# A change to a kernel

A Trainium2 kernel in raw Bass. Each change is traced through the code before it is run; then its result is given, and at the end why.

## The inputs

From the reference program:

~~~python
kernel_name = 'mk_xattn_ffn_d1_seqx_r4_6f6e0c'
~~~

The reference program's inputs, by name, type and shape:

~~~text
x: float32 [8, 512, 512]
ctx_512: float32 [8, 1601, 128]
L0_xattn_Wq: float32 [512, 512]
L0_xattn_Wkv_expand: float32 [1024, 128]
L0_xattn_Wout: float32 [512, 512]
L0_ffn_router_w: float32 [4096, 512]
L0_ffn_router_b: float32 [4096]
L0_ffn_expert_w: float32 [8, 512, 512]
L0_ffn_expert_b: float32 [8, 512]
~~~

## The kernel

This version passes the check below. Parts that the changes do not touch are left out, as marked.

~~~python
from contextlib import ExitStack
import concourse.bass as bass
from concourse import mybir
ALU = mybir.AluOpType
ACT = mybir.ActivationFunctionType
F32 = mybir.dt.float32
F32R = mybir.dt.float32r
BF16 = mybir.dt.bfloat16
AX_X = mybir.AxisListType.X
P = 128
B, S, H = 8, 512, 512
NH, HD = 16, 32
KC = H // P
QB = S // P
HC = P // HD
NE, O = 8, 512
# ... lines 17 to 24 left out
STACK_DMAS = 3 * HC // 2
# ... lines 26 to 28 left out
def build(nc, x, ctxT, wqT, wkvT, woT, routerT, router_b, expertT, expert_b, out):
    ctx = ExitStack()
    with ctx:
# ... lines 32 to 48 left out
        ident = keep("ident", [P, P], F32)
# ... lines 50 to 57 left out
        half = keep("half", [P, 1], F32)
# ... lines 59 to 63 left out
        wq_h = att("wq_h", [P, KC, H], F32R)
        wq_l = att("wq_l", [P, KC, H], F32R)
        wkv_h = att("wkv_h", [P, 2 * H], F32R)
        wkv_l = att("wkv_l", [P, 2 * H], F32R)
        xt = att("xt", [P, QB, H], F32)
# ... lines 69 to 76 left out
        QH, QL, KH, KL = range(4)
        qk_st = [att(f"qk_st{i}", [P, 2, HC, S], F32R) for i in range(KC)]
# ... lines 79 to 94 left out
        wo_h = att("wo_h", [P, KC, H], F32R)
        wo_l = att("wo_l", [P, KC, H], F32R)
# ... lines 97 to 106 left out
        wq_raw = raw("wq_raw", [P, KC, H], F32)
        wkv_raw = raw("wkv_raw", [P, 2 * H], F32)
        wo_raw = raw("wo_raw", [P, KC, H], F32)
# ... lines 110 to 118 left out
        EARLY = 3
# ... lines 120 to 136 left out
        second = ffn("second", [P, O], F32)
# ... lines 138 to 150 left out
        x1 = nc.dram_tensor("x1", [NT * P, H], F32, kind="Internal").ap()
        lg_all = nc.dram_tensor("lg_all", [NT * P, ND * O], F32, kind="Internal").ap()
        w_fix = nc.dram_tensor("w_fix", [NE, H, O], F32, kind="Internal").ap()
# ... lines 154 to 156 left out
        hT_all = nc.dram_tensor("hT_all", [NT * P, 2 * H], F32, kind="Internal").ap()
        pairs = [ctx.enter_context(nc.psum_tensor(f"pair{i}", [P, 2, 512], F32)) for i in range(2)]
        ps = [ctx.enter_context(nc.psum_tensor(f"ps{i}", [P, 512], F32)) for i in range(4, 8)]
        s_ps = pairs[0]
        e_ps = pairs[1]
        j_ps = ps[2:4]
        o_ps = ps[0]
        d_ps = ps[1]
        r_ps = d_ps[0:HC * QB, 0:P]
        last_o_ps, last_d_ps = j_ps
        first_x_ps = (j_ps[0], j_ps[1], o_ps, d_ps)
        first_k_ps, first_q_ps = e_ps[:, 0, :], e_ps[:, 1, :]
        l_ps = [pairs[i // 2][:, i % 2, :] for i in range(4)]
        h_ps = ps[0]
# ... lines 171 to 177 stand in the diff
            ew_hi ew_lo hT_out0 hT_out1 xe_in0 xe_in1 hT_in0 hT_in1
            y_mm acc y_out
        """.split()
# ... lines 181 to 183 left out
        def some(value):
            return not isinstance(value, int) or value > 0
# ... lines 186 to 192 left out
        PER_EXPERT = 3
# ... lines 194 to 197 left out
        ROUTED = (NT - 1 - FIRST_POST) * PER_ROUTE
# ... lines 199 to 207 left out
        def expert_pieces(t):
            if t == 0:
                return []
            first = ROUTED + (t - 1) * PER_EXPERT
            return [divmod(w, PIECES) for w in range(first, min(first + PER_EXPERT, FINISHING))]
        def last_sum(i):
            return xr[:, i, :] if i < 2 else o_sb[i - 1][:]
        def f32(ap):
            return ap.bitcast(F32)
        def three(pe, dst, lh, ll, rh, rl, start, stop):
            pe.matmul(dst, lh, rh, start=start, stop=False)
            pe.matmul(dst, lh, rl, start=False, stop=False)
            return pe.matmul(dst, ll, rh, start=False, stop=stop)
# ... lines 221 to 230 left out
        LAST = 7
        QUERY = {0: 0, 2: 1, 3: 2, 4: 3}
        VALUE = {0: 0, 2: 1, 3: 2, 4: 3}
# ... lines 234 to 239 stand in the diff
        INVERTED = 2
        REFINED = 3
        SCALED = 4
# ... lines 243 to 249 left out
        OUT_FIRST = ((1, 0), (1, 6), (2, 3), (3, 0))
        OUT_FIRST_LAST = ((1, 0), (1, 4), (2, 0), (2, 4))
        def key_rest(c):
# ... lines 253 to 259 stand in the diff
        def out_block(c, v, last):
            for i, (c0, v0) in enumerate(OUT_FIRST_LAST if last else OUT_FIRST):
                chunk = (c - c0) * UNITS + v - v0
# ... lines 263 to 270 left out
        NORMED = {"ln": "xn_ok", "ln2": "hn_ok"}
        def over_batches(eng, body, epilogue):
            body(0, True, True, True)
            with eng.Fori(1, B - 2) as b:
# ... lines 275 to 280 left out
        def raw_router(k):
            return routerT[:, k + 1, :].rearrange("(c p) o -> p c o", p=P)
        def spread(rows):
# ... lines 284 to 313 stand in the diff
                sp.wait_ge(s["nm_lo"], n + 1)
                for k, part in enumerate((nm_h, nm_l)):
# ... lines 316 to 328 stand in the diff
                sp.wait_ge(s["xT_mm"], b * QB)
                sp.dma_start(xt[:], tokens(x, b)).then_inc(s["x_in"], 16)
            def block(ap, b, i):
# ... lines 332 to 340 left out
            def body(b, first, more, further):
                for c in range(KC):
# ... lines 343 to 350 left out
                    if not first:
# ... lines 352 to 365 left out
                    if more or c == 0:
                        stack(n + AHEAD, (c + AHEAD) % KC)
                    if c == 0 and further:
                        load_x(b + 2)
                    if first and c == 1:
# ... lines 371 to 376 left out
            def load_corrections(c):
                sp.wait_ge(s["shifted"], (NB - KC + c) * UNITS)
                rows, base, ks, done = ((rows_e, base_e, slice(0, EARLY), s["base_in"]) if c == 2 else
                                        (rows_l, base_l, slice(EARLY, ND), s["late_in"]))
                if c == 2:
                    sp.dma_start(base[:], RAW_BASE).then_inc(done, 16)
                sp.dma_start(rows[:, :, 1, :], spread(rows_less[ks, :])).then_inc(done, 16)
                sp.dma_start(rows[0:1, :, 0, :], rows_bias[ks, :].rearrange("k o -> () k o")).then_inc(done, 16)
                if c == 3:
                    sp.wait_ge(s["summed"], NB - 1)
                    sp.dma_start(base[:], RAW_BASE).then_inc(done, 16)
            def load_block(t, i):
                sp.dma_start(xb[i][:], x1[bass.ds(t * P, P), :]).then_inc(s[f"xb_in{i}"], 16)
            def epilogue():
                sp.wait_ge(s["shifted"], NB * UNITS)
# ... lines 392 to 398 left out
                sp.wait_ge(s["pv"], (NB - 1) * QB + 1)
# ... lines 400 to 406 left out
            def pass_on(i):
                sp.wait_ge(s["hT_mm"], i + 1)
                load_block(i + 2, i % 2)
                sp.wait_ge(s["hT_hi"], i + 1)
# ... lines 411 to 418 stand in the diff
            sp.dma_start(bias_base[0:ND, :], router_b[0:1, :].broadcast_to([ND, O])).then_inc(s["prep_in"], 16)
            sp.dma_start(neg_expert[0:NE, :], expertT[0, :, :]).then_inc(s["prep_in"], 16)
            rows(0, 0)
            stack(2, 2)
# ... lines 423 to 504 left out
        def _(pe):
# ... lines 506 to 509 left out
            def norm_turn(g, i, bank):
                pe.wait_ge(s["xn_ok"], g + 1)
# ... lines 512 to 514 left out
            def queries(n, c, k, bank=j_ps[1]):
                if c == 0 and k == 0:
                    pe.wait_ge(s["xT_hi"], n + QB)
                    pe.wait_ge(s["xT_lo"], n + QB)
                cols = slice(c * P, (c + 1) * P)
                mm = three(pe, bank[:], wq_h[:, k, cols], wq_l[:, k, cols], xnT_h[:, k, :], xnT_l[:, k, :],
                           k == 0, k == KC - 1)
                if k == KC - 1:
                    mm.then_inc(s["q_mm"], 1)
            def keys(c, b, bank):
                if c == 0:
                    pe.wait_ge(s["ctx_split"], (b + 1) * 2)
                cols = slice(c * P, (c + 1) * P)
                three(pe, bank[:], wkv_h[:, cols], wkv_l[:, cols], ctx_h[:], ctx_l[:], True, True)\
                    .then_inc(s["k_mm"], 1)
            def values(kb, bank=j_ps[0]):
                rows = slice(kb * P, (kb + 1) * P)
                three(pe, bank[:], ctx_h[:, rows], ctx_l[:, rows], wkv_h[:, H:2 * H], wkv_l[:, H:2 * H],
                      True, True)\
                    .then_inc(s["v_mm"], 1)
# ... lines 535 to 540 left out
            def scores(n, c, v, heads=(0, 1), mask=False):
                u = n * UNITS + v
                i, pair = block_of(v), v % 2
                w = (i + 1) * P
                if v < 2 and 0 in heads:
                    wait_stacked(pe, n, pair)
                for j in heads:
                    hh = 2 * pair + j
                    if some(2 * u - 1):
                        pe.wait_ge(s["negmax"], 2 * u - 1 + j)
                    mm = pe.matmul(s_ps[:, j, 0:w], qk_st[c][0:STACK, 0, hh, i * P:w], qk_st[c][0:STACK, 1, hh, 0:w],
                                   start=True, stop=not mask)
                    if not mask:
                        mm.then_inc(s["scores"], 1)
                if mask:
                    for j in heads:
                        pe.matmul(s_ps[:, j, i * P:w], ident_r[:], mask_r[:], start=False, stop=True)\
                            .then_inc(s["scores"], 1)
            def turn_maxima(n, c):
                pe.wait_ge(s["negmax"], (n + 1) * UNITS * 2)
                if some(n - 1):
                    pe.wait_ge(s["refined"], 2 * (n - 1))
                pe.transpose(r_ps, nmax[:, c % 2, :], ident[:]).then_inc(s["turned"], 1)
            def shifted_scores(n, c, v, final=False):
                u = n * UNITS + v
                dst = s_ps if final and v % 2 else e_ps
                kb, pair = v // 2, v % 2
                w = S - kb * P
                if v == 0:
                    pe.wait_ge(s["rows_in"], (n + 1) * (16 * SHIFT_ROWS))
                if final and v:
                    if v >= 2:
                        pe.wait_ge(s["exps"], u - 1)
                elif some(u):
                    pe.wait_ge(s["exps"], u)
                for j in range(2):
                    hh = 2 * pair + j
# ... lines 578 to 582 left out
                mm.then_inc(s["shifted"], 1)
            def values_of(n, c, b, kb):
                pe.wait_ge(s["causal"], n * UNITS + 2 * kb + 2)
                pe.wait_ge(s["v_ok"], b * QB + kb + 1)
# ... lines 587 to 594 left out
                if kb > 0:
                    mm.then_inc(s["pv"], 1)
            def first_sums(n, turned):
                if turned:
                    pe.wait_ge(s["nm_hi"], n + 2)
                    pe.wait_ge(s["nm_lo"], n + 2)
                for hh in range(HC):
                    mm = pe.matmul(d_ps[hh * HD:(hh + 1) * HD, 0:P], ones[:], pT[0][:, hh, 0:P],
                                   start=True, stop=True, tile_position=(0, hh * HD), skip_group_check=True)
                mm.then_inc(s["pv"], 1)
            def other_sums(n):
                pe.wait_ge(s["added"], (n + 1) * ADDS)
                for hh in range(HC):
                    mm = pe.matmul(d_ps[hh * HD:(hh + 1) * HD, P:S], ones[:], acc[:, hh, :],
                                   start=True, stop=True, tile_position=(0, hh * HD), skip_group_check=True)
                mm.then_inc(s["summed"], 1)
            def last_group(kb):
                n, c, b = NB - 1, KC - 1, B - 1
                pe.wait_ge(s["exps"], n * UNITS + 2 * kb + 2)
                if kb == 0:
                    pe.wait_ge(s["x1_ok"], b * QB)
                    freed("Q", n)
                for hh in range(HC):
                    h = c * HC + hh
                    pe.matmul(last_o_ps[hh * HD:(hh + 1) * HD, kb * P:S], v_sb[:, kb, h * HD:(h + 1) * HD],
                              pT[kb][:, hh, :], start=(kb == 0), stop=(kb == QB - 1),
                              tile_position=(0, hh * HD), skip_group_check=True)
                for hh in range(HC):
                    mm = pe.matmul(last_d_ps[hh * HD:(hh + 1) * HD, kb * P:S], ones[:], pT[kb][:, hh, :],
                                   start=(kb == 0), stop=(kb == QB - 1), tile_position=(0, hh * HD),
                                   skip_group_check=True)
                mm.then_inc(s["summed" if kb == QB - 1 else "pv"], 1)
# ... lines 627 to 630 left out
            def first_scores(v):
                i, pair = block_of(v), v % 2
                dst = e_ps if pair else s_ps
                w = (i + 1) * P
                if v < 2:
                    wait_stacked(pe, 0, pair)
                else:
                    pe.wait_ge(s["negmax"], 2 * v - 2)
                for j in range(2):
                    hh = 2 * pair + j
                    pe.matmul(dst[:, j, 0:w], qk_st[0][0:STACK, 0, hh, i * P:w], qk_st[0][0:STACK, 1, hh, 0:w],
                              start=True, stop=False)
                for j in range(2):
# ... lines 644 to 656 stand in the diff
                for k in range(KC):
                    pe.matmul(first_q_ps[:, part], wq_h[:, k, CHUNK0], xnT_h[:, k, part], start=(half + k == 0), stop=False,
                              skip_group_check=True)
                    pe.matmul(first_q_ps[:, part], wq_h[:, k, CHUNK0], xnT_l[:, k, part], start=False, stop=False,
                              skip_group_check=True)
            pe.wait_ge(s["wq0_lo"], 1)
            for k in range(KC):
                mm = pe.matmul(first_q_ps, wq_l[:, k, CHUNK0], xnT_h[:, k, :], start=False, stop=(k == KC - 1),
                               skip_group_check=True)
            mm.then_inc(s["q_mm"], 1)
            keys(1, 0, j_ps[0])
            pe.wait_ge(s["wq1_hi"], 1)
            pe.wait_ge(s["wq1_lo"], 1)
            for k in range(KC):
                queries(1, 1, k)
            freed("K", 1)
            keys(2, 0, j_ps[0])
            pe.wait_ge(s["wv_hi"], 1)
            pe.wait_ge(s["wv_lo"], 1)
            values(0, o_ps)
            values(1, d_ps)
# ... lines 678 to 705 stand in the diff
                def take(bank, task, k):
                    freed(*held[bank])
                    held[bank] = (task, k)
                for c in range(KC):
# ... lines 710 to 716 left out
                        if chunk == 0:
                            take(out_bank(i, last), "WO", (b - 1) * QB + i)
                        project_out(b - 1, i, chunk, out_bank(i, last))
# ... lines 720 to 725 stand in the diff
                        shifted_scores(n, c, v, final)
                        g, vv = target(c, v - 1)
                        if not masked((c if v else c - 1) % KC, (v - 1) % UNITS, last) and (more or c + g < KC):
                            scores(n + g, (c + g) % KC, vv, (1,))
                        if c == 0 and v in VALUE and not first:
                            take(0, "V", b * QB + VALUE[v])
                            values(VALUE[v])
                        if v in QUERY and ahead:
                            if QUERY[v] == 0:
                                take(1, "Q", n + AHEAD)
                            queries(n + AHEAD, (c + AHEAD) % KC, QUERY[v])
                        if v == SUMMED and not (first and c == 0):
# ... lines 738 to 740 left out
                        if v == key_step(c) and ahead:
                            take(key_bank(c), "K", n + AHEAD)
                            keys((c + AHEAD) % KC, b if c == 0 else b + 1, j_ps[key_bank(c)])
# ... lines 744 to 753 left out
                        if more or c + g < KC:
                            if masked(c, v, last):
                                scores(n + g, (c + g) % KC, vv, mask=True)
                            else:
                                scores(n + g, (c + g) % KC, vv, (0,))
                        if v == TURN and (more or c < KC - 1):
                            turn_maxima(n + 1, c + 1)
            def epilogue():
                last_group(QB - 1)
                pe.wait_ge(s["exps"], NB * UNITS)
# ... lines 764 to 813 left out
            def route(t, i, more):
                pe.wait_ge(s["hT_hi"], t + 1)
                pe.wait_ge(s["hT_lo"], t + 1)
                for k in range(ND):
                    if k != 3 and some(t * ND + (k - 3 if k > 3 else k - 2)):
                        pe.wait_ge(s["lg_ok"], t * ND + (k - 3 if k > 3 else k - 2))
                    bank = l_ps[k % 4]
# ... lines 821 to 828 left out
            with pe.Fori(2, NT // 2 - 1) as pair:
                t = pair * 2
# ... lines 831 to 834 left out
            def experts(t, i, pair, loading):
                pe.wait_ge(s[f"hT_in{i}"], (pair + 1) * 16)
# ... lines 837 to 850 left out
            with pe.Fori(1, NT // 2 - 1) as pair:
                for i in range(2):
                    experts(pair * 2 + i, i, pair, False)
# ... lines 854 to 856 left out
        def _(act):
            def load_router(k):
                if k == 0:
                    act.wait_ge(s["q_mm"], NB)
                    act.wait_ge(s["k_mm"], NB)
                    act.wait_ge(s["v_mm"], B * QB)
                act.dma_start(w_raw[:, k], raw_router(k)).then_inc(s[f"fix{k}_in"], 16)
            def hi_router(k):
                if k == 0:
                    for pair in range(2):
                        wait_stacked(act, NB - 1, pair)
                act.wait_ge(s["fw_fix"], (k + 1) * FIXES)
                act.activation(w_h[:, k], w_raw[:, k], ACT.Copy).then_inc(s["fw_hi"], 1)
            def hi_weight(dst, src, loaded, done):
                act.wait_ge(s[loaded], 16)
                act.activation(dst, src, ACT.Copy).then_inc(s[done], 1)
            def turned_tokens(g, i, bank):
                act.wait_ge(s["xT_mm"], g + 1)
                act.activation(xnT_h[:, :, i * P:(i + 1) * P], bank[:].rearrange("p (k q) -> p k q", k=KC), ACT.Copy)\
                    .then_inc(s["xT_hi"], 1)
# ... lines 877 to 887 stand in the diff
                act.wait_ge(s["turned"], n + 1)
                if some(n * (16 * SHIFT_ROWS)):
                    act.wait_ge(s["rows_in"], n * (16 * SHIFT_ROWS))
                act.activation(nm_h[0:HC * QB, :], r_ps, ACT.Copy).then_inc(s["nm_hi"], 1)
# ... lines 892 to 896 left out
            def inverse(n, c, totals=d_ps):
                act.wait_ge(s["summed"], n + 1)
# ... lines 899 to 904 left out
                act.wait_ge(s["logs"], n + 1)
                act.activation(o[:], o[:], ACT.Exp, bias=zero[:], scale=-1.0).then_inc(s["recips"], 1)
            def norm_tokens(g, i):
# ... lines 908 to 921 stand in the diff
            act.wait_ge(s["ctx_in"], 16)
            act.activation(ctx_h[:], ctx_raw[:], ACT.Copy).then_inc(s["ctx_split"], 1)
            hi_weight(wkv_h[:, KEYS], wkv_raw[:, KEYS], "wk_in", "wk_hi")
            hi_weight(wq_h[:, :, CHUNK0], wq_raw[:, :, CHUNK0], "wq0_in", "wq0_hi")
# ... lines 926 to 953 stand in the diff
                for c in range(KC):
                    n = b * KC + c
                    ahead = more or c == 0
# ... lines 957 to 962 stand in the diff
                            act.wait_ge(s["pv"], (n - 1) * QB + kb + 1)
                            act.wait_ge(s["added"], (n - 1) * ADDS + max(v - 1, v % 2 + 1))
                        act.activation(pT[kb][:, pair:pair + 2, :], src[:, :, 0:S - kb * P], ACT.Exp, bias=zero[:])\
                            .then_inc(s["exps"], 1)
                        if c == 0 and v in VALUE and not first:
                            kv = VALUE[v]
                            act.wait_ge(s["v_mm"], b * QB + kv + 1)
                            if some(b):
                                act.wait_ge(s["pv"], (b * KC - 1) * QB + kv + 1)
                            act.activation(v_sb[:, kv, :], j_ps[0][:], ACT.Copy).then_inc(s["v_ok"], 1)
                        if QUERY.get(v) == KC - 1 and ahead:
                            hi_of(n + AHEAD, QH, "q", j_ps[1])
                        if c == 0 and more:
                            for i in TURNED.get(v, ()):
                                turned_tokens((b + 1) * QB + i, i, j_ps[1 - i % 2])
                        if v == key_step(c) and ahead:
                            hi_of(n + AHEAD, KH, "k", j_ps[key_bank(c)])
# ... lines 980 to 982 left out
                        if (c, v) in split and not (first and c == 0):
                            d = split[c, v]
                            if first:
                                act.wait_ge(s["prep_out"], PREPARED)
                            hi_outputs(n - c + d, d % KC, b if d >= 0 else b - 1)
                        if v == INVERTED and not (first and c == 0):
                            inverse(n - 1, (c - 1) % KC)
                        if last and (c, v) in FIXED:
                            load_router(FIXED.index((c, v)))
                        if (c, v) in NORMALISED and further:
                            i = NORMALISED.index((c, v))
                            norm_tokens((b + 2) * QB + i, i)
# ... lines 995 to 1044 left out
            def tanh_gap(t):
# ... lines 1046 to 1053 left out
                act.activation(w2[:], w2[:], ACT.Identity, scale=-0.5, bias=half[:]).then_inc(s["w2_ok"], 1)
# ... lines 1055 to 1064 left out
            def copy_logits(t, k):
                act.wait_ge(s["lg_mm"], t * ND + k + 1)
                if t < NT - 2:
# ... lines 1068 to 1071 left out
                    dst = ev_c[:] if k == 6 else (ev_a, ev_b)[k // 3][:, k % 3, :]
                else:
# ... lines 1074 to 1083 left out
                    dst = (ev_a[:, 0, :], ev_a[:, 1, :], ev_a[:, 2, :], ev_d[:, 0, :], ev_d[:, 1, :], ev_c[:],
                           ev_a[:, 0, :])[k]
                act.activation(dst, l_ps[k % 4], ACT.Copy).then_inc(s["lg_ok"], 1)
# ... lines 1087 to 1168 left out
        def _(dve):
            def statistics(g, slot, src, name):
                dve.bn_stats(stats[:, slot, :], src).then_inc(s[name + "_st"], 1)
# ... lines 1172 to 1174 left out
                    dve.wait_ge(s[NORMED[name]], g + 1 - SLOTS[name])
                dve.memset(turn[:], 0.0)
                dve.bn_aggr(moments[:, slot, :], stats[:, slot, :]).then_inc(s[name + "_var"], 1)
            def normed(g, slot, src, dst, name, ok):
# ... lines 1179 to 1187 stand in the diff
                elif i == 0:
                    dve.wait_ge(s["x_in"], (b + 1) * 16)
                statistics(b * QB + i, i, xt[:, i, :], "ln")
                mean_variance(b * QB + i, i, "ln")
            def norm_block(i):
                normed(i, i, xt[:, i, :], xt[:, i, :], "ln", "xn_ok")
            def turned_tokens(g, i, bank):
                dve.wait_ge(s["xT_hi"], g + 1)
                cols = slice(i * P, (i + 1) * P)
                dve.tensor_tensor(xnT_l[:, :, cols], bank[:].rearrange("p (k q) -> p k q", k=KC),
                                  f32(xnT_h[:, :, cols]), ALU.subtract).then_inc(s["xT_lo"], 1)
            def lo_of(n, part, name, bank):
                dve.wait_ge(s[name + "_hi"], n + 1)
                full, heads = bank, heads_of(n)
                hi = f32(heads[:, part - 1])
                if name == "q":
                    dve.scalar_tensor_tensor(heads[:, part], full[:], SCALE, hi, ALU.mult, ALU.subtract)\
                        .then_inc(s["q_lo"], 1)
                else:
                    dve.tensor_tensor(heads[:, part], full[:], hi, ALU.subtract).then_inc(s["k_lo"], 1)
            def maxima(n, c, v, mask=False):
                u = n * UNITS + v
                i, pair = block_of(v), v % 2
                if v == 0 and some(n - 1):
                    dve.wait_ge(s["turned"], n - 1)
                if mask:
                    at = 2 * pair * QB + i
                    dve.wait_ge(s["scores"], 2 * u + 2)
                    dve.tensor_reduce(nmax[:, c % 2, at:at + QB + 1:QB], s_ps[:, :, 0:(i + 1) * P], AX_X, ALU.max,
                                      negate=True).then_inc(s["negmax"], 2)
                for j in range(0 if mask else 2):
                    at = (2 * pair + j) * QB + i
                    dve.wait_ge(s["scores"], 2 * u + 1 + j)
                    row = s_ps[:, j, 0:(i + 1) * P]
                    dve.tensor_tensor_reduce(row, row, future[:, S - (i + 1) * P:S], -1.0, -MASKED, ALU.add, ALU.min,
                                             accum_out=nmax[:, c % 2, at:at + 1]).then_inc(s["negmax"], 1)
            def lo_shift(n):
                dve.wait_ge(s["nm_hi"], n + 1)
                if some(n * (16 * SHIFT_ROWS)):
                    dve.wait_ge(s["rows_in"], n * (16 * SHIFT_ROWS))
                rows = slice(0, HC * QB)
                dve.tensor_tensor(nm_l[rows, :], r_ps, f32(nm_h[rows, :]), ALU.subtract).then_inc(s["nm_lo"], 1)
            def refined(n, c, totals=d_ps):
# ... lines 1231 to 1235 left out
            def scaled(n, c, totals=o_ps):
# ... lines 1237 to 1239 left out
            def residual(b, i, bank):
                dve.wait_ge(s[f"xr_in{i % 2}"], (b * (QB // 2) + i // 2 + 1) * 16)
                dve.wait_ge(s["wo_mm"], b * QB + i + 1)
                dve.tensor_tensor(xr[:, i % 2, :], j_ps[bank][:], xr[:, i % 2, :], ALU.add).then_inc(s["x1_ok"], 1)
# ... lines 1244 to 1248 left out
                dve.wait_ge(s["wo_mm"], (B - 1) * QB + i + 1)
                dve.tensor_tensor(last_sum(i), l_ps[i], last_sum(i), ALU.add).then_inc(s["x1_ok"], 1)
            for i in range(QB):
# ... lines 1252 to 1258 stand in the diff
            lo_of(0, QL, "q", first_q_ps)
            lo_of(1, KL, "k", j_ps[0])
            for i in range(2):
                block_statistics(1, i)
            lo_of(1, QL, "q", j_ps[1])
            for i in range(2, QB):
                block_statistics(1, i)
            def first_maxima(v):
                i, pair = block_of(v), v % 2
                at = 2 * pair * QB + i
                dve.wait_ge(s["scores"], 2 * v + 2)
                dve.tensor_reduce(nmax[:, 0, at:at + QB + 1:QB], (e_ps if pair else s_ps)[:, :, 0:(i + 1) * P], AX_X,
# ... lines 1271 to 1278 stand in the diff
                maxima(1, 1, v)
            def body(b, first, more, further):
                last = not more
                for c in range(KC):
                    n = b * KC + c
                    ahead = more or c == 0
                    for v in range(UNITS):
                        if v == TURN + 1 and (more or c < KC - 1):
                            lo_shift(n + 1)
                        if not (first and c == 0):
# ... lines 1289 to 1292 left out
                        i = None if first else summed_block(c, v, last)
                        if i is not None:
                            residual(b - 1, i, out_bank(i, last))
                        if (c, v) == key_rest(c) and ahead:
                            lo_of(n + AHEAD, KL, "k", j_ps[key_bank(c)])
                        if c == 0 and more:
                            for i in TURNED.get(v, ()):
                                turned_tokens((b + 1) * QB + i, i, j_ps[1 - i % 2])
# ... lines 1301 to 1305 left out
                        if QUERY.get(v) == KC - 1 and ahead:
                            lo_of(n + AHEAD, QL, "q", j_ps[1])
# ... lines 1308 to 1330 left out
            def fix_router(k, q):
                half = slice(q % 2 * (KC // 2), (q % 2 + 1) * (KC // 2))
                w = w_raw[:, k, half]
                if q == 0:
                    dve.wait_ge(s[f"fix{k}_in"], 16)
                    if k == 0:
                        dve.wait_ge(s["base_in"], 3 * 16)
                        dve.wait_ge(s["added"], (NB - 1) * ADDS)
# ... lines 1339 to 1341 left out
                if q < 2:
                    dve.tensor_tensor(w, w, base[:, half], ALU.subtract).then_inc(s["fw_fix"], 1)
# ... lines 1344 to 1368 left out
            def lo_block(t, i):
                dve.wait_ge(s["hT_hi"], t + 1)
                dve.tensor_tensor(hT_l[i], h_ps[:].rearrange("p (k q) -> p k q", k=KC), f32(hT_h[i]),
                                  ALU.subtract).then_inc(s["hT_lo"], 1)
# ... lines 1373 to 1377 left out
            def lo_router(e):
                dve.wait_ge(s["fw_hi"], e + 1)
                dve.tensor_tensor(w_l[:, e], w_raw[:, e], f32(w_h[:, e]), ALU.subtract).then_inc(s["fw_lo"], 1)
# ... lines 1381 to 1383 left out
            def best_two(t, piece):
# ... lines 1385 to 1399 left out
                else:
# ... lines 1401 to 1408 left out
                    dve.tensor_tensor(second[:], tree[:, 4], tree[:, 9], ALU.max).then_inc(s["second_ok"], 1)
                    dve.wait_ge(s["second_ok"], t + 1)
                    dve.tensor_tensor(gap, tree[:, 8], second[:], ALU.subtract).then_inc(s["gap_ok"], 1)
# ... lines 1412 to 1484 left out
            def lo_expert(e):
                dve.wait_ge(s["ew_hi"], e + 1)
                dve.tensor_tensor(w_l[:, e], w_raw[:, e], f32(w_h[:, e]), ALU.subtract).then_inc(s["ew_lo"], 1)
# ... lines 1488 to 1508 left out
        def _(pool):
            pool.memset(ident[:], 0.0).then_inc(s["const_z"], 1)
# ... lines 1511 to 1513 left out
            pool.memset(half[:], 0.5).then_inc(s["const_z"], 1)
# ... lines 1515 to 1525 left out
            pool.tensor_tensor(ident_r[:], ident[:], zero[:].broadcast_to([P, P]), ALU.add).then_inc(s["const_r"], 1)
            pool.tensor_tensor(mask_r[:], diagonal, zero[:].broadcast_to([P, P]), ALU.add).then_inc(s["const_r"], 1)
            def lo_context(b):
                pool.wait_ge(s["ctx_split"], b * 2 + 1)
                pool.tensor_tensor(ctx_l[:], ctx_raw[:], f32(ctx_h[:]), ALU.subtract).then_inc(s["ctx_split"], 1)
            def split_context(b):
                pool.wait_ge(s["ctx_in"], (b + 1) * 16)
                if some(b * KC):
                    pool.wait_ge(s["k_mm"], b * KC)
                    pool.wait_ge(s["v_mm"], b * QB)
                pool.tensor_tensor(ctx_h[:], ctx_raw[:], zero[:].broadcast_to([P, S]), ALU.add).then_inc(s["ctx_split"], 1)
                lo_context(b)
            def constants(groups):
                rows = slice(STACK, STACK + SHIFT_ROWS)
                for k in groups:
                    if some(k):
                        pool.wait_ge(s["st_ones"], k)
                    pool.memset(f32(qk_st[k][rows, 1]), 1.0).then_inc(s["st_ones"], 1)
                pool.wait_ge(s["st_ones"], groups[-1] + 1)
            def lo_outputs(n, c):
                pool.wait_ge(s["o_hi"], n + 1)
                pool.tensor_tensor(oT_l[:, c, :], o_sb[OUT_BUF[c]][:], f32(oT_h[:, c, :]), ALU.subtract)\
# ... lines 1548 to 1565 left out
            def first_deviations(half):
                cols = slice(2 * half, 2 * half + 2)
                pool.wait_ge(s["ln_var"], 2 * half + 2)
                pool.tensor_tensor(rstd[:, cols], moments[:, cols, 1], eps[:].broadcast_to([P, 2]), ALU.add)\
                    .then_inc(s["ln_rs"], 1)
                pool.wait_ge(s["ln_rs"], 4 * half + 1)
                pool.tensor_tensor(rstd[:, cols], rstd[:, cols], minus_half[:].broadcast_to([P, 2]), ALU.pow)\
                    .then_inc(s["ln_rs"], 3)
            def lo_weight(made, dst, src, hi, done):
                pool.wait_ge(s[made], 1)
# ... lines 1576 to 1592 stand in the diff
                offset(g, i, "ln", nmean)
            def add(n, v):
                kb, pair = v // 2, 2 * (v % 2)
                at = n * ADDS + v - 2
                heads = slice(pair, pair + 2)
                if kb == 1:
                    if some(n):
                        pool.wait_ge(s["summed"], n)
                    pool.tensor_tensor(acc[:, heads, :], pT[0][:, heads, P:S], pT[1][:, heads, :], ALU.add)\
                        .then_inc(s["added"], 1)
                else:
                    pool.wait_ge(s["added"], at - 1)
                    cols = slice((kb - 1) * P, S - P)
                    pool.tensor_tensor(acc[:, heads, cols], acc[:, heads, cols], pT[kb][:, heads, :], ALU.add)\
                        .then_inc(s["added"], 1)
            def hide_future(u, kb, v):
                pool.wait_ge(s["exps"], u + 1)
                pair = 2 * (v % 2)
                diag = pT[kb][:, pair:pair + 2, 0:P]
                pool.affine_select(out=diag, in_=diag, compare_op=ALU.is_ge, fill=0.0, base=0,
# ... lines 1613 to 1618 stand in the diff
                .then_inc(s["prep_ok"], 1)
            pool.tensor_tensor(bias_row[router_rows, :], bias_row[router_rows, :], bias_base[router_rows, :],
                               ALU.subtract).then_inc(s["prep_ok"], 1)
            def whole(w):
                return w.rearrange("(p a) o -> p (a o)", p=P)
            def copy_weight(at, k, src):
                if at:
                    pool.wait_ge(s["fixed"], at * 16)
                pool.dma_start(w_fix[k], src).then_inc(s["fixed"], 16)
# ... lines 1628 to 1638 left out
            def body(b, first, more, further):
                for c in range(KC):
                    n = b * KC + c
                    for v in range(UNITS):
                        if n < NB - 1:
                            hide_future(n * UNITS + v, v // 2, v)
                        if v >= 2 and n < NB - 1:
                            pool.wait_ge(s["causal"], n * UNITS + v + 1)
# ... lines 1647 to 1650 left out
                        if (c, v) in split and not (first and c == 0):
# ... lines 1652 to 1671 left out
            done = 0
# ... lines 1673 to 1711 left out
~~~

## The check

Each version is built for the chip and then run in the instruction-level simulator with its race detector on. The run must end, and the outputs must be finite and agree with the reference within bounds. A version can fail by a data race, a semaphore race, a deadlock, NaN or inf, wrong values, a read of memory that it has not written, or a refusal by the build. The simulator fills memory that was never written with NaN and refuses most reads of bytes that still belong to an earlier tile.

## Change 1, to the kernel above

~~~diff
--- before.py
+++ after.py
@@ -171,7 +171,7 @@
         taken_ps = [ps[1][:], ps[2][:]]
         names = """
             const_z const_one const_mask const_r wk_in wv_in wq0_in wq_in wo_in wk_hi wq0_hi wq1_hi wq_hi wv_hi wo_hi wk_lo wq0_lo wq1_lo wq_lo wv_lo wo_lo x0_in x1_in x2_in x_in ctx_in ln_st ln_var ln_rs ln_nm ln_nb xn_ok xT_mm xT_hi xT_lo ctx_split q_mm q_hi q_lo
-            k_mm k_hi k_lo first0 first1 stacked0 stacked1 st_ones v_mm v_ok scores negmax turned nm_hi nm_lo rows_in shifted exps causal added pv summed
+            k_mm k_hi k_lo first0 first1 second0 second1 stacked0 stacked1 st_ones v_mm v_ok scores negmax turned nm_hi nm_lo rows_in shifted exps causal added pv summed
             logs recips refined o_ok o_hi o_lo wo_mm x1_ok xr_in0 xr_in1 xs_in0 xs_in1 x1_out0 x1_out1
             fw_hi fw_lo prep_in prep_ok prep_out base_in late_in fw_fix fixed fix_erows one_ok xb_in0 xb_in1 ln2_st ln2_var ln2_rs ln2_nm ln2_nb hn_ok
             hT_mm hT_hi hT_lo lg_mm lg_ok lg_first0 lg_first1 lg_first2 lg_out_a lg_out_b lg_out_c lg_out_d lg_in0 lg_in1 top gap_ok th_ok second_ok u_ok w2_ok count first_step c_sum c_half c_ok
@@ -234,6 +234,7 @@
         SUMMED = 1
         STATISTICS = ((2, 0), (2, 1), (3, 0), (3, 1))
         NORMALISED = ((2, 7), (3, 1), (3, 3), (3, 7))
+        WARMING = 26
         LAST_GROUP = {3: 0, 5: 1, 7: 2}
         TURNED = {6: (0, 1), 7: (2, 3)}
         OUT_BUF = (0, 1, 2, 0)
@@ -253,7 +254,7 @@
             return {0: (0, 5), 1: (1, 7), 2: (2, 7), 3: (3, 7)}[c]
         FIX_EXPERT = 1
         EXPERT_FIXES = 2 * NE
-        FIXED = ((1, 0), (1, 1), (2, 0), (3, 0), (3, 1), (3, 2))
+        FIXED = ((2, 0), (2, 1), (3, 0), (3, 1), (3, 2), (3, 3))
         FIXES = 5
         FIX_EARLY = {(3, 0): tuple((0, q) for q in range(FIXES)),
                      (3, 4): tuple((1, q) for q in range(FIXES - 1))}
@@ -284,30 +285,31 @@
             return rows.rearrange("k o -> () k o").broadcast_to([P, rows.shape[0], O])
         def heads_of(n):
             return qk_second if isinstance(n, int) and n == 1 else qk
-        def stack_head(queue, n, c, hh):
-            done = f"first{hh // 2}" if isinstance(n, int) and n == 0 else f"stacked{hh // 2}"
-            for g, (q, k) in enumerate(((QH, KH), (QL, KH), (QH, KL))):
-                queue.dma_start(f32(qk_st[c][g * HD:(g + 1) * HD, :, hh]),
-                                f32(heads_of(n)[hh * HD:(hh + 1) * HD, q:k + 1:k - q])).then_inc(s[done], 16)
+        FIRST_STACKS = ("first", "second")
+        STACK_SP = ((0, 1), (0, 2), (0, 0), (1, 2), (1, 0), (1, 1))
+        STACK_ACT = ((3, 2), (3, 1), (2, 1), (3, 0), (2, 2), (2, 0))
+        STACK_SECOND = ((0, 0), (1, 1), (0, 2), (1, 0), (0, 1), (1, 2), (2, 0), (3, 1), (2, 2), (3, 0), (2, 1), (3, 2))
+        def stack_part(queue, n, c, hh, g):
+            done = f"{FIRST_STACKS[n] if isinstance(n, int) and n < 2 else 'stacked'}{hh // 2}"
+            q, k = ((QH, KH), (QL, KH), (QH, KL))[g]
+            queue.dma_start(f32(qk_st[c][g * HD:(g + 1) * HD, :, hh]),
+                            f32(heads_of(n)[hh * HD:(hh + 1) * HD, q:k + 1:k - q])).then_inc(s[done], 16)
         def wait_stacked(eng, n, pair):
-            if isinstance(n, int) and n == 0:
-                eng.wait_ge(s[f"first{pair}"], 16 * STACK_DMAS)
+            if isinstance(n, int) and n < 2:
+                eng.wait_ge(s[f"{FIRST_STACKS[n]}{pair}"], 16 * STACK_DMAS)
             else:
-                eng.wait_ge(s[f"stacked{pair}"], n * (16 * STACK_DMAS))
+                eng.wait_ge(s[f"stacked{pair}"], (n - 1) * (16 * STACK_DMAS))
         FIRST_X = ("x0_in", "x1_in", "x2_in", "x_in")
         KEYS, VALUES = slice(0, H), slice(H, 2 * H)
         CHUNK0, CHUNK1, CHUNKS = slice(0, P), slice(P, 2 * P), slice(2 * P, H)
+        WQ_ROWS = wqT.rearrange("(c p) n -> p c n", p=P)
         block = ctx.enter_context(nc.Block())
         @block.sync
         def _(sp):
-            for i in range(QB):
+            for i in (0, 2):
                 sp.dma_start(xt[:, i, :], x[i * P:(i + 1) * P, :]).then_inc(s[FIRST_X[i]], 16)
             sp.dma_start(ctx_raw[:], ctxT[0:P, :]).then_inc(s["ctx_in"], 16)
-            wq_rows = wqT.rearrange("(c p) n -> p c n", p=P)
-            sp.dma_start(wkv_raw[:, KEYS], wkvT[:, KEYS]).then_inc(s["wk_in"], 16)
-            sp.dma_start(wq_raw[:, :, CHUNK0], wq_rows[:, :, CHUNK0]).then_inc(s["wq0_in"], 16)
-            sp.dma_start(wq_raw[:, :, P:H], wq_rows[:, :, P:H]).then_inc(s["wq_in"], 16)
-            sp.dma_start(wkv_raw[:, VALUES], wkvT[:, VALUES]).then_inc(s["wv_in"], 16)
+            sp.dma_start(wq_raw[:, :, P:H], WQ_ROWS[:, :, P:H]).then_inc(s["wq_in"], 16)
             sp.dma_start(wo_raw[:], woT.rearrange("(c p) n -> p c n", p=P)).then_inc(s["wo_in"], 16)
             def rows(n, c):
                 sp.wait_ge(s["nm_hi"], n + 1)
@@ -316,13 +318,13 @@
                     row = slice(STACK + k, STACK + k + 1)
                     sp.dma_start(f32(qk_st[c][row, 0].rearrange("p h (i q) -> p (h i) q", q=P)),
                                  f32(part[0:HC * QB, :])).then_inc(s["rows_in"], 16)
-            def stack(n, c, heads=range(HC)):
+            def stack(n, c, parts=tuple((hh, g) for hh in range(HC) for g in range(3))):
                 sp.wait_ge(s["k_hi"], n + 1)
                 sp.wait_ge(s["k_lo"], n + 1)
                 sp.wait_ge(s["q_hi"], n + 1)
                 sp.wait_ge(s["q_lo"], n + 1)
-                for hh in heads:
-                    stack_head(sp, n, c, hh)
+                for hh, g in parts:
+                    stack_part(sp, n, c, hh, g)
             def tokens(ap, b):
                 return ap[b * S:(b + 1) * S, :].rearrange("(i p) h -> p i h", p=P)
             def load_x(b):
@@ -411,8 +413,8 @@
                 sp.wait_ge(s["hT_lo"], i + 1)
                 sp.dma_start(hT_all[i * P:(i + 1) * P, :], flat(i)).then_inc(s[f"hT_out{i % 2}"], 16)
             load_x(1)
-            stack(0, 0, (0, 2))
-            stack(1, 1, (0, 2))
+            stack(0, 0, STACK_SP)
+            stack(1, 1, STACK_SECOND)
             sp.dma_start(own_row[0:ND, :], routerT[0, 1:NE, :]).then_inc(s["prep_in"], 16)
             sp.dma_start(neg_row[0:ND, :], routerT[0, 0:1, :].broadcast_to([ND, O])).then_inc(s["prep_in"], 16)
             sp.dma_start(bias_row[0:ND, :], router_b[1:NE, :]).then_inc(s["prep_in"], 16)
@@ -644,13 +646,16 @@
                     pe.matmul(dst[:, j, i * P:w], ident_r[:], mask_r[:], start=False, stop=True)\
                         .then_inc(s["scores"], 1)
             pe.wait_ge(s["const_one"], 1)
+            for _ in range(WARMING):
+                pe.transpose(s_ps[:, 0, 0:P], ident[:], ident[:])
             for i in range(QB):
                 norm_turn(i, i, first_x_ps[i])
-            pe.wait_ge(s["wk_hi"], 1)
-            pe.wait_ge(s["wk_lo"], 1)
-            keys(0, 0, first_k_ps)
             pe.wait_ge(s["wq0_hi"], 1)
             for half in range(2):
+                if half:
+                    pe.wait_ge(s["wk_hi"], 1)
+                    pe.wait_ge(s["wk_lo"], 1)
+                    keys(0, 0, first_k_ps)
                 pe.wait_ge(s["xT_hi"], 2 * half + 2)
                 pe.wait_ge(s["xT_lo"], 2 * half + 2)
                 part = slice(half * 2 * P, (half + 1) * 2 * P)
@@ -678,28 +683,21 @@
             freed("Q", 1)
             pe.wait_ge(s["wq_hi"], 1)
             pe.wait_ge(s["wq_lo"], 1)
-            for k in range(2):
+            for k in range(KC):
                 queries(2, 2, k)
+            for kb, bank in ((2, o_ps), (3, d_ps)):
+                pe.wait_ge(s["v_ok"], kb - 1)
+                values(kb, bank)
             freed("K", 0)
             freed("Q", 0)
             pe.wait_ge(s["const_r"], 2)
             for v in range(UNITS):
                 first_scores(v)
-                if v in (1, 2):
-                    queries(2, 2, v + 1)
-                if v == 4:
-                    pe.wait_ge(s["v_ok"], 1)
-                    values(2, o_ps)
-            pe.wait_ge(s["v_ok"], 2)
+            pe.wait_ge(s["v_ok"], QB)
             turn_maxima(0, 0)
-            pe.wait_ge(s["v_ok"], 3)
-            values(3, o_ps)
             for v in range(LEAD):
                 scores(1, 1, v, (0, 1) if v < LEAD - 1 else (0,))
             pe.wait_ge(s["st_ones"], KC)
-            pe.wait_ge(s["wo_hi"], 1)
-            pe.wait_ge(s["wo_lo"], 1)
-            pe.wait_ge(s["v_ok"], QB)
             def body(b, first, more, further):
                 last = not more
                 held = [("K", b * KC + AHEAD - 1), ("Q", b * KC + AHEAD - 1)]
@@ -720,6 +718,9 @@
                     def turn_tokens(i):
                         take(1 - i % 2, "LNT", (b + 1) * QB + i)
                         norm_turn((b + 1) * QB + i, i, j_ps[1 - i % 2])
+                    if first and c == 1:
+                        pe.wait_ge(s["wo_hi"], 1)
+                        pe.wait_ge(s["wo_lo"], 1)
                     for v in range(UNITS):
                         out = not first and out_block(c, v, last) is not None
                         final = last and c == KC - 1
@@ -877,11 +878,9 @@
             def hi_of(n, part, name, bank):
                 act.wait_ge(s[name + "_mm"], n + 1)
                 if not isinstance(n, int) or n >= 2:
-                    if isinstance(n, int) and n == 2:
-                        wait_stacked(act, 0, 0)
-                        wait_stacked(act, 0, 1)
-                    wait_stacked(act, n - 1, 0)
-                    wait_stacked(act, n - 1, 1)
+                    stacked = 0 if isinstance(n, int) and n == 2 else n - 1
+                    wait_stacked(act, stacked, 0)
+                    wait_stacked(act, stacked, 1)
                 act.activation(heads_of(n)[:, part], bank[:], ACT.Copy, scale=SCALE if name == "q" else 1.0)\
                     .then_inc(s[name + "_hi"], 1)
             def hi_shift(n):
@@ -908,14 +907,19 @@
                 act.wait_ge(s["ln_nb"], g + 1 - QB)
                 act.activation(xt[:, i, :], xt[:, i, :], ACT.Identity, scale=rstd[:, i:i + 1], bias=nmean[:, i:i + 1])\
                     .then_inc(s["xn_ok"], 1)
+            for i in (1, 3):
+                act.dma_start(xt[:, i, :], x[i * P:(i + 1) * P, :]).then_inc(s[FIRST_X[i]], 16)
+            act.dma_start(wkv_raw[:, KEYS], wkvT[:, KEYS]).then_inc(s["wk_in"], 16)
+            act.dma_start(wq_raw[:, :, CHUNK0], WQ_ROWS[:, :, CHUNK0]).then_inc(s["wq0_in"], 16)
+            act.dma_start(wkv_raw[:, VALUES], wkvT[:, VALUES]).then_inc(s["wv_in"], 16)
             act.preload_act_table_set("natural_log_exp_and_others")
-            def stack(n, heads):
+            def stack(n, parts):
                 act.wait_ge(s["k_hi"], n + 1)
                 act.wait_ge(s["k_lo"], n + 1)
                 act.wait_ge(s["q_hi"], n + 1)
                 act.wait_ge(s["q_lo"], n + 1)
-                for hh in heads:
-                    stack_head(act, n, n, hh)
+                for hh, g in parts:
+                    stack_part(act, n, n, hh, g)
             def first_values(kb, bank):
                 act.wait_ge(s["v_mm"], kb + 1)
                 act.activation(v_sb[:, kb, :], bank[:], ACT.Copy).then_inc(s["v_ok"], 1)
@@ -926,28 +930,28 @@
             for i in range(QB):
                 turned_tokens(i, i, first_x_ps[i])
             hi_weight(wq_h[:, :, CHUNK1], wq_raw[:, :, CHUNK1], "wq_in", "wq1_hi")
+            hi_weight(wq_h[:, :, CHUNKS], wq_raw[:, :, CHUNKS], "wq_in", "wq_hi")
             hi_of(0, KH, "k", first_k_ps)
-            hi_weight(wq_h[:, :, CHUNKS], wq_raw[:, :, CHUNKS], "wq_in", "wq_hi")
             hi_weight(wkv_h[:, VALUES], wkv_raw[:, VALUES], "wv_in", "wv_hi")
             hi_of(0, QH, "q", first_q_ps)
             hi_of(1, KH, "k", j_ps[0])
-            stack(0, (1,))
+            stack(0, STACK_ACT[:3])
             hi_of(1, QH, "q", j_ps[1])
-            stack(0, (3,))
-            stack(1, (1, 3))
+            stack(0, STACK_ACT[3:])
             first_values(0, o_ps)
             first_values(1, d_ps)
             hi_weight(wo_h[:], wo_raw[:], "wo_in", "wo_hi")
+            first_values(2, o_ps)
+            first_values(3, d_ps)
             hi_of(2, QH, "q", j_ps[1])
             hi_of(2, KH, "k", j_ps[0])
-            first_values(2, o_ps)
+            for i in range(QB - 1):
+                norm_tokens(QB + i, i)
             hi_shift(0)
-            first_values(3, o_ps)
-            for i in range(QB):
-                norm_tokens(QB + i, i)
+            norm_tokens(QB + QB - 1, QB - 1)
             act.wait_ge(s["prep_in"], 5 * 16)
             act.activation(neg_expert[0:NE, :], neg_expert[0:NE, :], ACT.Copy, scale=-1.0).then_inc(s["prep_ok"], 1)
-            for name in ("wk_lo", "wq0_lo", "wq1_lo", "wq_lo", "wv_lo", "wo_lo"):
+            for name in ("wk_lo", "wq0_lo", "wq1_lo", "wq_lo", "wv_lo"):
                 act.wait_ge(s[name], 1)
             def body(b, first, more, further):
                 last = not more
@@ -957,6 +961,8 @@
                     for v in range(UNITS):
                         u = n * UNITS + v
                         kb, pair = v // 2, 2 * (v % 2)
+                        if first and c == 0 and v == 2:
+                            act.wait_ge(s["wo_lo"], 1)
                         src = s_ps if last and c == KC - 1 and v % 2 else e_ps
                         act.wait_ge(s["shifted"], u + 1)
                         if some(n):
@@ -1179,9 +1185,6 @@
                 dve.wait_ge(s[name + "_rs"], (g + 1) * 2)
                 dve.tensor_scalar(dst, src, moments[:, slot, 0:1], rstd[:, slot:slot + 1], ALU.subtract, ALU.mult)\
                     .then_inc(s[ok], 1)
-            def lo_weight(made, dst, src, hi, done):
-                dve.wait_ge(s[made], 1)
-                dve.tensor_tensor(dst, src, f32(hi), ALU.subtract).then_inc(s[done], 1)
             def block_statistics(b, i):
                 if b == 0:
                     dve.wait_ge(s[FIRST_X[i]], 16)
@@ -1252,7 +1255,6 @@
                 block_statistics(0, i)
             for i in range(QB):
                 norm_block(i)
-            lo_weight("wk_hi", wkv_l[:, KEYS], wkv_raw[:, KEYS], wkv_h[:, KEYS], "wk_lo")
             for i in range(QB):
                 turned_tokens(i, i, first_x_ps[i])
             lo_of(0, KL, "k", first_k_ps)
@@ -1271,8 +1273,8 @@
                                   ALU.max, negate=True).then_inc(s["negmax"], 2)
             for v in range(UNITS):
                 first_maxima(v)
+            lo_of(2, QL, "q", j_ps[1])
             lo_shift(0)
-            lo_of(2, QL, "q", j_ps[1])
             lo_of(2, KL, "k", j_ps[0])
             dve.wait_ge(s["const_mask"], 1)
             for v in range(LEAD):
@@ -1576,17 +1578,16 @@
                 pool.tensor_tensor(dst, src, f32(hi), ALU.subtract).then_inc(s[done], 1)
             first_deviations(0)
             first_deviations(1)
-            pool.wait_ge(s["wk_lo"], 1)
+            pool.wait_ge(s["xn_ok"], QB)
             lo_context(0)
+            lo_weight("wk_hi", wkv_l[:, KEYS], wkv_raw[:, KEYS], wkv_h[:, KEYS], "wk_lo")
             for cols, made, done in ((CHUNK0, "wq0_hi", "wq0_lo"), (CHUNK1, "wq1_hi", "wq1_lo"), (CHUNKS, "wq_hi", "wq_lo")):
                 lo_weight(made, wq_l[:, :, cols], wq_raw[:, :, cols], wq_h[:, :, cols], done)
             lo_weight("wv_hi", wkv_l[:, VALUES], wkv_raw[:, VALUES], wkv_h[:, VALUES], "wv_lo")
             pool.wait_ge(s["const_r"], 2)
-            for name in ("wq0_lo", "wq1_lo", "wq_lo", "wv_lo"):
+            for name in ("wk_lo", "wq0_lo", "wq1_lo", "wq_lo", "wv_lo"):
                 pool.wait_ge(s[name], 1)
             constants(range(KC))
-            lo_weight("wo_hi", wo_l[:], wo_raw[:], wo_h[:], "wo_lo")
-            pool.wait_ge(s["wo_lo"], 1)
             def scales(b, i):
                 g = b * QB + i
                 deviation(g, i, "ln")
@@ -1613,6 +1614,8 @@
                                    pattern=[[0, 2], [1, P]], channel_multiplier=-1).then_inc(s["causal"], 1)
             for i in range(QB):
                 scales(1, i)
+            lo_weight("wo_hi", wo_l[:], wo_raw[:], wo_h[:], "wo_lo")
+            pool.wait_ge(s["wo_lo"], 1)
             pool.wait_ge(s["prep_in"], 5 * 16)
             router_rows = slice(0, ND)
             pool.tensor_tensor(neg_row[router_rows, :], neg_row[router_rows, :], own_row[router_rows, :], ALU.subtract)\
~~~

### Trace

1. Hunks in diff order.
- Names: adds semaphores `second0` and `second1`.
- `WARMING = 26` is new, and `FIXED` moves from (1,0).. to (2,0)..(3,3).
- `stack_head` becomes `stack_part` with three order tables. `wait_stacked` uses first, second, or stacked with `n - 1`.
- SP keeps x blocks 0 and 2, ctx, the wq rest and wo. ACT issues x1, x3, wk, wq0 and wv.
- SP stacks `STACK_SP` for n=0 and all 12 parts for n=1.
- PE: 26 warming transposes into `s_ps`, `keys(0)` placed between the query halves, whole `queries(2,2)`, `values(2,o_ps)` and `values(3,d_ps)` before the first scores, and wo waits moved to c=1.
- ACT: new `hi_of` waits, reordered prologue, `wo_lo` wait moved to c=0, v=2.
- DVE: loses the wk low split, and `lo_of(2,QL)` now precedes `lo_shift(0)`.
- Pool: gains the wk split, and the wo split follows `scales(1,i)`.

2. Do the stack counts match? `STACK_DMAS` = 3*4//2 = 6, so a pair needs 96. `STACK_SP` holds (0,1),(0,2),(0,0),(1,2),(1,0),(1,1): six parts, all with hh//2 = 0, giving `first0` = 96. `STACK_ACT` holds (3,2),(3,1),(2,1),(3,0),(2,2),(2,0): heads 2 and 3, every g once, split 3 and 3 by the two slices, giving `first1` = 96. `STACK_SECOND` lists all twelve (hh,g) pairs once, giving `second0` = `second1` = 96. No part is missing or doubled.

3. Are the slices the same bytes? g=0,1,2 picks (QH,KH), (QL,KH), (QH,KL), as the old `enumerate` did, and ACT passes c = n = 0 to `stack_part(act, n, n, hh, g)`. Same destinations.

4. Can a `stacked` wait be met by the wrong DMAs? n=2 is now the first user, at (2-1)*96 = 96; n=3 wants 192. `stack(3)` needs `k_hi` >= 4, which comes from `hi_of(3,KH)`, and that waits `wait_stacked(act, 2, ...)` = 96 on both. So increments of n=3 cannot enter before n=2 is full. A loop trip n=4 wants 288 after three stacks (2,3,4); the last, n=31, wants 30*96. The Trainium skill's DMA page warns against in-flight DMAs sharing a semaphore; here each wait takes the full total of a drained set, which meets that warning.

5. Overwriting `qk`: `hi_of(2,...)` writes `heads_of(2)` = `qk`, read by stack 0. The new code waits `first0` and `first1` through `stacked = 0`. `qk_second` is read by stack 1 and no printed line writes it by that name after n=1, so dropping that wait exposes no printed write by that name. DVE's `lo_of(2,QL)` follows `q_hi` >= 3, so it inherits the same order. Layout lines 79 to 94 are not shown. PE still waits `second0`/`second1` in `scores(1,1,v)` for v<2 if LEAD is at least 2 (its value is unseen), ahead of `shifted`, hence ahead of any exp.

6. Input loads. Every x block increments its own semaphore: `x0_in`, `x1_in`, `x2_in`, `x_in`. `load_x(1)` reuses `x_in`, but first waits `xT_mm` >= 4, long after DVE met 16. ACT's three weight loads are still waited by `hi_weight`. `WQ_ROWS` is defined before the block, and `load_x(1)` cannot overwrite `xt` before PE has transposed it.

7. Warming. `pe.transpose(s_ps[:, 0, 0:P], ident[:], ident[:])` sits after `const_one`, the same gate the `norm_turn` calls stand behind. It is fp32 to fp32 PSUM. Does another engine touch `pairs[0]` then? The first reader is DVE's first maxima, gated by `scores` from PE. Later `first_scores` writes use `start=True`, so leftovers are overwritten. Writes from one PE queue land in issue order by the PSUM page.

8. `keys(0)` between query halves. It writes `e_ps[:,0]`; the open query group is `e_ps[:,1]`, another bank, so its bits are not cleared. Needed: `wk_hi` (ACT), `wk_lo` (Pool), `ctx_split` >= 2. Pool waits `xn_ok` >= 4, then `lo_context(0)`, then wk low. `xn_ok` comes from DVE `norm_block`, fed by Pool's earlier deviations and the x loads. DVE's turned tokens need ACT and PE transposes only. No circle. ACT runs wq1 and wq splits before `hi_of(0,KH)`; both need only `wq_in`.

9. Values. `values(0,o_ps)` and `values(1,d_ps)` follow `xT_lo` >= 4, so the transposed tokens in those banks are spent. `values(2,o_ps)` waits `v_ok` >= 1, and `values(3,d_ps)` waits `v_ok` >= 2, each being ACT's read of that bank. ACT order: first_values 0, 1, wo high, 2, 3, then `hi_of(2,QH)`. PE has issued everything for `v_mm` 4 and `q_mm` 3 by then without needing ACT's later work. `turn_maxima(0,0)` writes `d_ps` after `v_ok` >= 4. Body reads of `v_sb` are covered by the same wait.

10. Does the shift chain deadlock? ACT `hi_shift(0)` now follows norm tokens 4, 5, 6. These need `ln_nb`, from Pool `scales(1,i)`, needing `ln_var` up to 7; DVE does block statistics for batch 1 before its first maxima, gated by `load_x(1)` only. Pool's path before it (weight splits, constants) needs only early ACT conversions. DVE `lo_of(2,QL)` before `lo_shift(0)` needs `q_hi` 3, made before `hi_shift`. Then `lo_of(2,KL)` has `k_hi` 3 already. The chain runs.

11. Pool's wo split. `wo_hi` is made early; `wo_lo` follows `scales(1,3)`. ACT in batch 0, c=0, v=2 waits `wo_lo`; Pool reaches it before `body`, needing no exp. The following `prep_in` wait needs SP DMAs queued before `rows(0,0)`. No circle.

12. Could anything overwrite `wo_raw` early? The start of the `raw` layout (line 106) is left out. ACT writes `pT[0]` at v=0,1 before the wait and `pT[1]` at v=2 after it. By size, `wq_raw` is 8192 bytes, equal to `pT[0]` if it is 4*512 fp32, and `wkv_raw` 4096 follows, so an overlay in declaration order puts `wo_raw` at 12288, beyond `pT[0]`. That fits the chosen v==2 but rests on unseen addresses. Pool's own `acc` writes come later in its queue, though that claim needs more than issue order across cores; it waits `wo_lo` itself. SP's c=1 work follows `stack(3)`, whose `q_hi` >= 4 is made at ACT v=4, past `wo_lo`.

13. PE's wo use. `project_out` serves batch b-1, so first in b=1; PE waits `wo_hi` and `wo_lo` at first, c=1. Closed.

14. `FIXED` has six entries still, k=0..5. All batch-end `q_mm`, `k_mm`, `v_mm` totals are issued in c=0, so (2,0) waits on finished work. DVE fixes router 0 at (3,0) and 1 at (3,4); loads are at (2,0) and (2,1). Later loads only delay consumers, and ACT does not wait on those fixes inside the printed steps.

15. Semaphore supply: the printed names total under the 256 on the core, of which some are reserved, with two more. The f-string picks `FIRST_STACKS[n]` only for integer n<2, so a loop expression never indexes the tuple.

16. Weighing: counts, banks and wait chains all close. The riskiest new access is ACT's `pT[0]` write before `wo_lo`, closed for `pT[1]` onward by `act.wait_ge(s["wo_lo"], 1)` at v==2 and for `pT[0]` only by the likely layout. The forecast is a pass, with a data race over hidden aliasing as the remaining risk.

Verdict before the run: it passes the check (chance of passing: 85 in 100).

### Result

The version passed the check. It also gave the right result on a Trainium2 chip.

## Why change 1 passed

A near version failed with a semaphore race:

~~~text
SemaphoreRace: SP (I-189) increments semaphore 144:stacked0 from 96 to 112 and is not ordered after PE (I-1598)'s wait for it >= 96, which can be met by SP (I-164) (incremented it to 16), SP (I-165) (incremented it to 32), SP (I-166) (incremented it to 48), SP (I-167) (incremented it to 64), SP (I-168) (incremented it to 80), SP (I-169) (incremented it to 96) and also by SP (I-165) (incremented it to 32), SP (I-166) (incremented it to 48), SP (I-167) (incremented it to 64), SP (I-168) (incremented it to 80), SP (I-169) (incremented it to 96) and this update: on hardware the wait may pass after either.
~~~

From that version to this one:

~~~diff
--- before.py
+++ after.py
@@ -172,5 +172,5 @@
         names = """
             const_z const_one const_mask const_r wk_in wv_in wq0_in wq_in wo_in wk_hi wq0_hi wq1_hi wq_hi wv_hi wo_hi wk_lo wq0_lo wq1_lo wq_lo wv_lo wo_lo x0_in x1_in x2_in x_in ctx_in ln_st ln_var ln_rs ln_nm ln_nb xn_ok xT_mm xT_hi xT_lo ctx_split q_mm q_hi q_lo
-            k_mm k_hi k_lo first0 first1 stacked0 stacked1 st_ones v_mm v_ok scores negmax turned nm_hi nm_lo rows_in shifted exps causal added pv summed
+            k_mm k_hi k_lo first0 first1 second0 second1 stacked0 stacked1 st_ones v_mm v_ok scores negmax turned nm_hi nm_lo rows_in shifted exps causal added pv summed
             logs recips refined o_ok o_hi o_lo wo_mm x1_ok xr_in0 xr_in1 xs_in0 xs_in1 x1_out0 x1_out1
             fw_hi fw_lo prep_in prep_ok prep_out base_in late_in fw_fix fixed fix_erows one_ok xb_in0 xb_in1 ln2_st ln2_var ln2_rs ln2_nm ln2_nb hn_ok
@@ -286,17 +286,18 @@
         def heads_of(n):
             return qk_second if isinstance(n, int) and n == 1 else qk
+        FIRST_STACKS = ("first", "second")
         STACK_SP = ((0, 1), (0, 2), (0, 0), (1, 2), (1, 0), (1, 1))
         STACK_ACT = ((3, 2), (3, 1), (2, 1), (3, 0), (2, 2), (2, 0))
         STACK_SECOND = ((0, 0), (1, 1), (0, 2), (1, 0), (0, 1), (1, 2), (2, 0), (3, 1), (2, 2), (3, 0), (2, 1), (3, 2))
         def stack_part(queue, n, c, hh, g):
-            done = f"first{hh // 2}" if isinstance(n, int) and n == 0 else f"stacked{hh // 2}"
+            done = f"{FIRST_STACKS[n] if isinstance(n, int) and n < 2 else 'stacked'}{hh // 2}"
             q, k = ((QH, KH), (QL, KH), (QH, KL))[g]
             queue.dma_start(f32(qk_st[c][g * HD:(g + 1) * HD, :, hh]),
                             f32(heads_of(n)[hh * HD:(hh + 1) * HD, q:k + 1:k - q])).then_inc(s[done], 16)
         def wait_stacked(eng, n, pair):
-            if isinstance(n, int) and n == 0:
-                eng.wait_ge(s[f"first{pair}"], 16 * STACK_DMAS)
+            if isinstance(n, int) and n < 2:
+                eng.wait_ge(s[f"{FIRST_STACKS[n]}{pair}"], 16 * STACK_DMAS)
             else:
-                eng.wait_ge(s[f"stacked{pair}"], n * (16 * STACK_DMAS))
+                eng.wait_ge(s[f"stacked{pair}"], (n - 1) * (16 * STACK_DMAS))
         FIRST_X = ("x0_in", "x1_in", "x2_in", "x_in")
         KEYS, VALUES = slice(0, H), slice(H, 2 * H)
~~~

The likeliest break was the handover from stack 1 to stack 2. In the near version `stack(1, 1, STACK_SECOND)` raises `stacked0` to 96 (I-164 to I-169), and PE (I-1598) waits for 96. I-189, taking it to 112, is likely the first `stacked0` increment of `stack(2, 2)`. That stack waits only for `k_hi`, `k_lo`, `q_hi` and `q_lo` at 3. ACT makes `q_hi` and `k_hi` 3 after `stacked = 0 if isinstance(n, int) and n == 2 else n - 1`, so after `first0` and `first1` alone. Nothing then makes stack 1 land before I-189, which can stand in for a missing increment.

The kernel before the change shared `stacked0` too, but its `hi_of(2, ...)` also ran `wait_stacked(act, n - 1, 0)`, holding stack 2 back until 96.

Now `FIRST_STACKS[n]` sends stack 1 to `second0` and `second1`, 6 × 16 = 96 each, with no later increments. `stacked0` starts at stack 2, and `(n - 1) * (16 * STACK_DMAS)` matches. Stack 3 follows `hi_of(3, ...)`, which waits for 96 on both. The rule comes from the message; the DMA skill page likewise warns that two DMAs in flight on one semaphore can meet a wait early.

The trace in hindsight. Step 4 decided it: n=2 is "now the first user" of `stacked`, and stack 3 cannot start before 96; step 5 adds that dropping the ACT wait exposes no printed write of `qk_second` by that name. It did not say that this wait had also ordered the shared semaphore.

Step 10 is false: batch 1 statistics are "gated by `load_x(1)` only". `lo_of(1, QL, "q", j_ps[1])`, needing `q_hi` 2, stands between blocks 0,1 and 2,3; the chain still runs.

Step 12 guessed the raw layout, and step 5 left LEAD and lines 79 to 94 open. The passes show no race from that layout; the addresses stay unseen.

To carry over. When a change drops a wait because its buffer is no longer reused, check whether that wait also kept the next group of DMA increments off a shared semaphore; if so, either order the next group after the increments that the wait counts or after that wait, or give each group that can be in flight its own semaphore, with the later wait counts rebased.
